# A change to a kernel

A Trainium2 kernel in raw Bass. Each change is traced through the code before it is run; then its result is given, and at the end why.

## The inputs

The reference program's inputs, by name, type and shape:

~~~text
x: float32 [4, 512, 256]
ctx_1024: float32 [4, 512, 256]
mask_Bx1x1xS2_if0: int32 [4, 1, 1, 512]
g_xattn: float32 [1]
g_ffn: float32 [1]
L0_xattn_wq: float32 [256, 256]
L0_xattn_bq: float32 [256]
L0_xattn_wk: float32 [256, 256]
L0_xattn_bk: float32 [256]
L0_xattn_wv: float32 [256, 256]
L0_xattn_bv: float32 [256]
L0_xattn_gqw: float32 [512, 1]
L0_xattn_gkw: float32 [512, 1]
L0_xattn_wo: float32 [256, 256]
L0_xattn_bo: float32 [256]
L0_ffn_Wq: float32 [256, 256]
L0_ffn_bq: float32 [256]
L0_ffn_Wk: float32 [256, 256]
L0_ffn_bk: float32 [256]
L0_ffn_Wv: float32 [256, 256]
L0_ffn_bv: float32 [256]
L0_ffn_Wo: float32 [256, 256]
L0_ffn_bo: float32 [256]
L0_ffn_router_w: float32 [256, 1]
L0_ffn_router_b: float32 [1]
L0_ffn_W1: float32 [4, 256, 1024]
L0_ffn_b1: float32 [4, 1024]
L0_ffn_W2: float32 [4, 1024, 256]
L0_ffn_b2: float32 [4, 256]
L0_ffn_ln1_g: float32 [256]
L0_ffn_ln1_b: float32 [256]
L0_ffn_ln2_g: float32 [256]
L0_ffn_ln2_b: float32 [256]
~~~

## The kernel

This version passes the check below. Parts that the changes do not touch are left out, as marked.

~~~python
import numpy as np
import concourse.bass as bass
from concourse import mybir
from contextlib import ExitStack
fp32 = mybir.dt.float32
fp32r = mybir.dt.float32r
int32 = mybir.dt.int32
uint32 = mybir.dt.uint32
ALU = mybir.AluOpType
ACT = mybir.ActivationFunctionType
AX = mybir.AxisListType
def gated_block_kernel(nc, x, ctx, g_xattn, g_ffn, wq, bq, wk, bk, wv, bv, gqw, gkw, wo, bo,
                       Wq, Bq, Wk, Bk, Wv, Bv, Wo, Bo, router_w, router_b, W1, b1, W2, b2,
                       ln1_g, ln1_b, ln2_g, ln2_b, out):
    B, S, D = x.shape
    H = 16
    DH = D // H
    E, _, F = W1.shape
    P = 128
    TT = S // P
    KD = D // P
    NT = B * TT
    NTOK = B * S
    NF = F // P
    EPS = 1e-5
# ... lines 26 to 28 left out
    SLOT = 256
    SA = SLOT // P
    MAXS = NTOK // SLOT + E - 1
    COLS = (MAXS + 1) * SA
    PAD = 2 * NTOK
    qk_dram = nc.dram_tensor("qk_dram", (4, 2, P, S), fp32, kind="Internal").ap()
    m_dram = nc.dram_tensor("m_dram", (2, 32, 4, 32), fp32, kind="Internal").ap()
    x1_dram = nc.dram_tensor("x1_dram", (NTOK, D), fp32, kind="Internal").ap()
    res_dram = nc.dram_tensor("res_dram", (NTOK, D), fp32, kind="Internal").ap()
    xf_dram = nc.dram_tensor("xf_dram", (NTOK, D), fp32, kind="Internal").ap()
    es = ExitStack()
    with es:
        def sb(name, shape, dt=fp32):
            return es.enter_context(nc.sbuf_tensor(name, shape, dt))
# ... lines 43 to 49 left out
        rows_bc = sb("rows_bc", [P, 9, D])
        BO, BO2, BV, G1, B1, RW, G2, B2, GRW = range(9)
        b1_col = sb("b1_col", [P, E * NF])
# ... lines 53 to 60 left out
        t_r = sb("t_r", [P, TT, D])
# ... lines 62 to 75 left out
        mv = [sb(f"mv{l}", [P, TT, 2]) for l in range(3)]
        var_eps = sb("var_eps", [P, TT])
        rstd = [sb(f"rstd{l}", [P, TT]) for l in range(3)]
# ... lines 79 to 81 left out
        keys = sb("keys", [P, NT])
        b2_bc = sb("b2_bc", [P, E, D])
        with ExitStack() as attention:
            def att(name, shape, dt=fp32):
                return attention.enter_context(nc.sbuf_tensor(name, shape, dt))
            W1_sb = att("W1_sb", [P, E * KD, F])
# ... lines 88 to 103 left out
        xin, cin = xc[:, 0:TT, :], xc[:, TT:2 * TT, :]
        xT, cT = xcT[:, 0:KD, :], xcT[:, KD:2 * KD, :]
        oT = oC[:, 0:KD, :]
        W2_sb = [xc, xcT[:, :, :].rearrange("p k (h d) -> p (k h) d", d=D), oC[:, :, :].rearrange("p k (h d) -> p (k h) d", d=D), w_first]
# ... lines 108 to 120 stand in the diff
        slot_x = sb("slot_x", [P, SA, D])
        slot_z = sb("slot_z", [P, SA, D])
# ... lines 123 to 140 stand in the diff
        pv = psum("pv", [P, 512])
        SEMS = {}
        def sems(names):
            return [SEMS.setdefault(n, sem(n)) for n in names.split()]
        x_loaded, c_loaded, w_loaded, W_loaded, gates_loaded = sems("x_loaded c_loaded w_loaded W_loaded gates_loaded")
        pool_ready, stack_ready, v1_ready, consts_ready, gates_ready = sems("pool_ready stack_ready v1_ready consts_ready gates_ready")
        bn_done, ve_done = sems("bn_done ve_done")
        mv_done, rstd_done = sems("mv_done0 mv_done1 mv_done2"), sems("rstd_done0 rstd_done1 rstd_done2")
        rg_done, xg_done, csum_done, g4_done, gk_done, t1_done, o_done, xb_done, x1_done, src_done, res_done = sems(
            "rg_done xg_done csum_done g4_done gk_done t1_done o_done xb_done x1_done src_done res_done")
        xT_full, cT_full, gv_full, Q_full, V_full, Y_full, sT_full, qk_full, v_full, O_full, A_full = sems(
            "xT_full cT_full gv_full Q_full V_full Y_full sT_full qk_full v_full O_full A_full")
        xT_done, cT_done, sT_done, hi_done, lo_done, v_done, max_done, mneg_done, mT_done = sems(
            "xT_done cT_done sT_done hi_done lo_done v_done max_done mneg_done mT_done")
        m_stored, x1_stored, res_stored, xf_stored, r_loaded = sems("m_stored x1_stored res_stored xf_stored r_loaded")
        m_loaded, qk_stored, stack_loaded = sems("m_loaded0 m_loaded1"), sems("qk_stored0 qk_stored1 qk_stored2 qk_stored3"), sems("stack0 stack1 stack2 stack3")
        sc_full, exp_done, pv_done, av_done, rec_done, an_done, aT_done = sems("sc_full exp_done pv_done av_done rec_done an_done aT_done")
# ... lines 158 to 174 stand in the diff
            return m // 16, m // 8 % 2, m // 2 % 4, 1 - m % 2
        def rows_of(c, n):
            return slice(64 * c, 64 * c + n)
# ... lines 178 to 187 left out
        VECTOR = {-103: (("x", 0),), -101: (("x", 1),), -100: (("x", 2),), -98: (("x", 3), ("x", TT)),
                  -93: (("scale", 0),), -92: (("scale", 1),), -91: (("scale", 2), ("scale", 3)), -88: (("cT", 0),), -86: (("cT", 1),), -81: (("gv", 0),),
                  -79: (("Q", 0),), -76: (("V", 0),), -73: (("Q", 1),), -71: (("V", 1),), -65: (("Y", 0),), -64: (("x1", 0),), -62: (("x1", 1),),
                  -63: (("Y", 1),), -61: (("x1", 2),), -60: (("x1", 3), ("x1", TT)), -56: (("src", 0), ("src", 1)), -54: (("src", 2), ("src", 3)),
                  -43: (("q", 0),), -40: (("q", 1),), -38: (("k", 0),), -35: (("k", 1),), -33: (("v", 0),), -31: (("v", 1),),
                  75: (("O", 0),), 76: (("r", 0),), 77: (("O", 1),), 78: (("r", 1),), 79: (("r", 2),), 80: (("r", 3), ("r", TT)),
                  81: (("dot", 0),), 83: (("dot", 1),), 86: (("dot", 2),), 96: (("dot", 3),), 111: (("xn", 0), ("xn", 1)), 113: (("xn", 2), ("xn", 3))}
        VECTOR.update({16 * g + 18 + i: ((part, g),) for g in range(G) for i, part in ((0, "av"), (1, "rec")) + (((4, "aT"),) if g % 2 else ())})
# ... lines 196 to 204 stand in the diff
        OVER = 7
        FIRST_PART = [("cT", 0), ("cT", 1), ("xT", 0), ("xT", 1), ("gv", 0), ("Q", 0), ("V", 0), ("Q", 1), ("V", 1), ("Y", 0), ("Y", 1)]
        LEAD = FIRST_PART + [("sT", 0), ("sT", 1), ("q", 0), ("q", 1), ("k", 0), ("k", 1), ("v", 0), ("v", 1)]
        def at(table, u):
            return [(b, table[u - b * UNITS]) for b in range(B) if u - b * UNITS in table and (b > 0 or u >= -8)]
        def side_bank(task, i):
            return 1 if task in ("gv", "V") else 0 if task == "Q" else i % 2
        def wait(eng, s, value):
            if isinstance(value, int) and value <= 0:
                return
            eng.wait_ge(s, value)
# ... lines 216 to 220 left out
        def sp_program(sp):
# ... lines 222 to 271 left out
            for t in range(2):
                for hh in range(HG):
                    for gg in range(2):
# ... lines 275 to 277 left out
                        sp.dma_start(w_sb["Wo"][r:r + DH, t, :], Wo[h * DH:(h + 1) * DH, :]).then_inc(W_loaded, 16)
            load_batch(1)
            for side_of, js in (("q", (0, 1)), ("k", (2, 3))):
                for j in js:
                    store_qk(0, j)
                sp.wait_ge(stack_ready, 1)
                load_stack(0, 0, side_of)
# ... lines 285 to 291 stand in the diff
                                 (Q_full, B * 2), (V_full, B * 2), (Y_full, B * 2)):
                        sp.wait_ge(s, v)
# ... lines 294 to 300 stand in the diff
                        load_batch(b)
                    elif what == "store":
                        store_qk(b, i)
                    elif what == "stack":
                        if b > 0:
                            load_stack(b, i)
                    elif what == "maxima":
                        move_maxima(b, i)
                if u in FIRST_LAYERS:
# ... lines 310 to 315 stand in the diff
            pool.wait_ge(pool_ready, 2)
            nc.gpsimd.affine_select(out=ident[:, :], in_=ident[:, :], compare_op=ALU.not_equal, fill=1.0,
                                    base=0, pattern=[[-1, P]], channel_multiplier=1).then_inc(pool_ready, 1)
            steps = [0]
            def rsqrt(b, l):
                steps[0] += 1
                pool.wait_ge(mv_done[l], b * TT + TT)
                nc.gpsimd.tensor_scalar(var_eps[:, :], mv[l][:, :, 1], EPS, None, ALU.add).then_inc(ve_done, 1)
                pool.wait_ge(ve_done, steps[0])
                nc.gpsimd.tensor_tensor(rstd[l][:, :], var_eps[:, :], mhalf[:, :], ALU.pow).then_inc(rstd_done[l], 1)
# ... lines 326 to 328 left out
            def scale(b):
                rsqrt(b, 0)
                nc.gpsimd.tensor_tensor(rg[:, :], rstd[0][:, :], gqw_col[:, :], ALU.mult).then_inc(rg_done, 1)
            def bias(b):
                pool.wait_ge(xg_done, b * TT + TT)
                if b == 0:
                    pool.wait_ge(consts_ready, CONSTS)
                for t in range(TT):
# ... lines 337 to 342 stand in the diff
                for t in range(TT):
                    nc.gpsimd.tensor_tensor(t_a[:, t, :], t_a[:, t, :], rows_bc[:, BO2, :], ALU.add).then_inc(res_done, 1)
                pool.wait_ge(res_done, b * TT + TT)
                pool.dma_start(token_rows(res_dram, b), t_a[:, :, :]).then_inc(res_stored, 16)
                if b == 0:
                    load_residual(0)
            def load_residual(b):
                pool.wait_ge(res_stored, b * 16 + 16)
                pool.dma_start(t_r[:, :, :], token_rows(res_dram, b)).then_inc(r_loaded, 16)
# ... lines 352 to 354 left out
            def ffn_input(b):
                for t in range(TT):
                    pool.wait_ge(xn_done, b * TT + t + 1)
                    nc.gpsimd.tensor_tensor(t_r[:, t, :], t_r[:, t, :], rows_bc[:, G1, :], ALU.mult).then_inc(xfm_done, 1)
                for t in range(TT):
                    pool.wait_ge(xfm_done, b * TT + t + 1)
                    nc.gpsimd.tensor_tensor(t_r[:, t, :], t_r[:, t, :], rows_bc[:, B1, :], ALU.add).then_inc(xf_done, 1)
                pool.wait_ge(xf_done, b * TT + TT)
                pool.dma_start(token_rows(xf_dram, b), t_r[:, :, :]).then_inc(xf_stored, 16)
                if b < B - 1:
                    pool.wait_ge(xf_stored, b * 16 + 16)
                    load_residual(b + 1)
            nc.gpsimd.memset(KS[:, :, :].bitcast(fp32), 1.0).then_inc(stack_ready, 1)
            pool.wait_ge(stack_ready, 1)
            pool.wait_ge(gates_loaded, 48)
            pool.wait_ge(pool_ready, 3)
# ... lines 371 to 387 stand in the diff
                nc.gpsimd.tensor_tensor(an[:, :, g % 2, :], av_v[:, :, 0:DH], rec[:, :].unsqueeze(2).broadcast_to([P, S // 32, DH]), ALU.mult).then_inc(an_done, 1)
            for u in range(BEGIN, END + OVER):
                for b, what in at(GPSIMD, u):
                    if what[0] == "an":
                        normalised(b, what[1])
                    if what == "ln0":
                        scale(b)
                    elif what == "bias":
# ... lines 396 to 411 stand in the diff
            nc.scalar.activation(tg[:, :], gates[:, :], ACT.Tanh).then_inc(gates_ready, 1)
            def side_work(task, i, b):
                bank = side[side_bank(task, i)]
                if task == "xT":
                    act.wait_ge(xT_full, b * 2 + i + 1)
                    nc.scalar.activation(xT[:, i, :], bank[:, :], ACT.Identity, accum_out=xsum[:, i:i + 1]).then_inc(xT_done, 1)
                elif task == "cT":
                    act.wait_ge(cT_full, b * 2 + i + 1)
                    nc.scalar.activation(cT[:, i, :], bank[:, :], ACT.Identity).then_inc(cT_done, 1)
                elif task == "sT":
                    act.wait_ge(sT_full, b * 2 + i + 1)
                    nc.scalar.activation(srcT[:, i, :], bank[:, :], ACT.Identity).then_inc(sT_done, 1)
                elif task in "qk":
                    j = i + 2 * (task == "k")
                    act.wait_ge(qk_full, b * 4 + j + 1)
                    wait(act, qk_stored[j], b * 16)
                    nc.scalar.activation(HL[:, j, 0, :], bank[:, :], ACT.Identity, bias=cols[:, 3 + j // 2, i:i + 1]).then_inc(hi_done, 1)
# ... lines 429 to 442 left out
        def dve_program(dve):
# ... lines 444 to 583 left out
            for task, i in LEAD:
# ... lines 585 to 589 left out
                if (task, i) == ("Y", 1):
                    for t in range(TT + 1):
                        side_work("x1", t, 0)
                    for t in range(TT):
                        side_work("src", t, 0)
            for u in range(BEGIN, END + OVER):
                if 0 <= u + AHEAD < END:
                    row_maximum(u + AHEAD)
# ... lines 598 to 608 stand in the diff
            before_side = [None, None]
            def transposes(bank, src, c, full):
                for t in range(TT):
                    last = nc.tensor.transpose(bank[:, t * P:(t + 1) * P], src[:, t, c * P:(c + 1) * P], ident[:, :])
                last.then_inc(full, 1)
            def features_out(bank, w, c, src, k, full):
                last = nc.tensor.matmul(bank[:, :], w[:, k, c * P:(c + 1) * P], src[:, k, :], start=(k == 0), stop=(k == KD - 1))
                if k == KD - 1:
                    last.then_inc(full, 1)
            def tokens_out(bank, w, j, src, tt, full):
                t = 2 * j + tt
                for k in range(KD):
                    last = nc.tensor.matmul(bank[:, tt * D:(tt + 1) * D], src[:, k, t * P:(t + 1) * P], w[:, k, :], start=(k == 0), stop=(k == KD - 1))
                if tt == 1:
                    last.then_inc(full, 1)
            def side_work(task, i, half, b):
                bank = side[side_bank(task, i)]
                if half == 0:
                    if before_side[side_bank(task, i)]:
                        wait(pe, *before_side[side_bank(task, i)])
                    before_side[side_bank(task, i)] = release(task, i, b)
                if task == "xT":
                    pe.wait_ge(xg_done, b * TT + TT)
                    transposes(bank, t_a, i, xT_full)
                elif task == "cT":
                    pe.wait_ge(c_loaded, b * 16 + 16)
                    transposes(bank, cin, i, cT_full)
                elif task == "gv":
                    pe.wait_ge(xT_done, b * 2 + 2)
                    pe.wait_ge(csum_done, b * 2 + 2)
                    for a, (w, s) in enumerate((("wq", xsum), ("wk", csum))):
                        for c in range(KD):
                            for k in range(KD):
                                last = nc.tensor.matmul(bank[:, a * KD + c:a * KD + c + 1], w_sb[w][:, k, c * P:(c + 1) * P], s[:, k:k + 1], start=(k == 0), stop=(k == KD - 1))
                    last.then_inc(gv_full, 1)
                elif task == "Q":
                    features_out(bank, w_sb["wq"], i, xT, half, Q_full)
                elif task == "V":
                    features_out(bank, w_sb["wv"], i, cT, half, V_full)
                elif task == "Y":
                    pe.wait_ge(o_done, b * 2 + 2)
                    tokens_out(bank, w_sb["wo"], i, oT, half, Y_full)
                elif task == "sT":
                    pe.wait_ge(src_done, b * TT + TT)
                    transposes(bank, t_a, i, sT_full)
                elif task in "qk":
                    pe.wait_ge(sT_done, b * 2 + 2)
                    features_out(bank, w_sb["W" + task], i, srcT, half, qk_full)
                elif task == "v":
                    tokens_out(bank, w_sb["Wv"], i, srcT, half, v_full)
                elif task == "O":
                    pe.wait_ge(aT_done, b * 2 + 2)
                    tokens_out(bank, w_sb["Wo"], i, aT, half, O_full)
# ... lines 662 to 675 left out
            def weighted_values(r):
# ... lines 677 to 682 left out
                for hh in range(HG):
                    pair, c = pair_of(g % G, hh)
                    last = nc.tensor.matmul(pv[32 * hh:32 * hh + 32, :], V1[b % 2][:, kc, 8 * c + pair, :],
# ... lines 686 to 697 left out
            for u in range(BEGIN, END + OVER):
# ... lines 699 to 707 left out
                for b, (task, i, half) in at(BLOCKS, u):
                    side_work(task, i, half, b)
            for i in range(2):
                for half in range(2):
                    side_work("O", i, half, B - 1)
            tail_pe(pe)
        hid_bank = [bank[:, 0:SLOT] for bank in (sc[0], sc[1], amax[2], side[1])]
        PARTS = ((0, 0), (1, 0), (0, 1))
# ... lines 716 to 751 stand in the diff
                pool.sem_inc(pool_passed, 1)
                for a in range(SA):
                    nc.gpsimd.indirect_dma_start(out_rows, bass.IndirectOffsetOnAxis(ap=ids_now[:, a:a + 1], axis=0), slot_z[:, a, :], None,
                                                 bounds_check=NTOK - 1, oob_is_err=False).then_inc(out_stored, 16)
            def sent(n):
                pool.wait_ge(out_stored, (n + 1) * 16 * SA)
# ... lines 758 to 768 stand in the diff
                    pool.wait_ge(xb_ready, i + 2)
                    pool.sem_inc(pool_passed, 1)
# ... lines 771 to 776 stand in the diff
                    send(i)
                    load_rows(slot_x1, x1_dram, load_now, slot_x1_loaded)
                    sent(i)
# ... lines 780 to 794 stand in the diff
            act.wait_ge(ends_ready, 1)
            act.sem_inc(hid_done, 4)
            def x_high(n):
                act.wait_ge(slot_T, n + 1)
                nc.scalar.activation(slot_xT[:, 0, :, :].rearrange("p k n -> p (k n)"), side[0][:, :], ACT.Identity).then_inc(slot_xh, 1)
            x_high(0)
            for e, first, end in expert_slots(act):
                with act.Fori(first, end) as i:
                    for f in range(NF):
# ... lines 804 to 810 stand in the diff
            dve.wait_ge(dot_done, B * (TT + 2))
            dve.wait_ge(bn_done, B * 3 * TT)
            step = [0]
            def link(ins):
                step[0] += 1
                ins.then_inc(route_step, 1)
                dve.wait_ge(route_step, step[0])
# ... lines 818 to 865 stand in the diff
                nc.vector.tensor_tensor(slot_xT[:, 1, :, :].rearrange("p k n -> p (k n)"), side[0][:, :], slot_xT[:, 0, :, :].bitcast(fp32).rearrange("p k n -> p (k n)"), ALU.subtract).then_inc(slot_xT_done, 1)
# ... lines 867 to 889 stand in the diff
                    nc.vector.tensor_scalar(slot_z[:, a, :], slot_z[:, a, :], mv[0][:, a, 0:1], rstd[0][:, a:a + 1], ALU.subtract, ALU.mult).then_inc(z_step, 1)
# ... lines 891 to 923 stand in the diff
            pe.wait_ge(ends_ready, 1)
            pe.sem_inc(y_full, 1)
            def transpose_x(n):
                pe.wait_ge(slot_x_loaded, (n + 1) * 16 * SA)
                for k in range(KD):
                    for a in range(SA):
                        last = nc.tensor.transpose(side[0][:, k * SLOT + a * P:k * SLOT + (a + 1) * P], slot_x[:, a, k * P:(k + 1) * P], ident[:, :])
                last.then_inc(slot_T, 1)
            def up(e, i, f):
# ... lines 933 to 940 stand in the diff
                if f == 0:
# ... lines 942 to 955 stand in the diff
                        up(e, i, f)
                        if f >= 4:
                            down(e, i, f - 4)
                    transpose_x(i + 1)
                    for f in range(NF - 4, NF):
                        down(e, i, f)
            pe.wait_ge(slot_free, end + 2)
            pe.wait_ge(slot_x_loaded, (end + 1) * 16 * SA)
# ... lines 964 to 998 left out
~~~

## The check

Each version is built for the chip and then run in the instruction-level simulator with its race detector on. The run must end, and the outputs must be finite and agree with the reference within bounds. A version can fail by a data race, a semaphore race, a deadlock, NaN or inf, wrong values, a read of memory that it has not written, or a refusal by the build. The simulator fills memory that was never written with NaN and refuses most reads of bytes that still belong to an earlier tile.

## Change 1, to the kernel above

~~~diff
--- before.py
+++ after.py
@@ -108,13 +108,16 @@
         hid = t_a[:, :, :].rearrange("p t d -> p (t d)").rearrange("p (r f n) -> p r f n", r=2, f=2)
         W1_lo = sb("W1_lo", [P, E * KD, F], fp32r)
         W2_lo = sb("W2_lo", [P, E * NF, D], fp32r)
-        W1_hi = sb("W1_hi", [P, E * KD, F], fp32r)
-        hid_lo, hid_hi = sb("hid_lo", [P, NF, SLOT], fp32r), sb("hid_hi", [P, NF, SLOT], fp32r)
+        W1_hi = [sb(f"W1_hi{e}", [P, KD, F], fp32r) for e in range(1, E)]
+        hid_hi, hid_lo = sb("hid_hi", [P, NF, SLOT], fp32r), sb("hid_lo", [P, NF, SLOT], fp32r)
         lo_hot = hid_hi[:, :, :].rearrange("p f n -> p (f n)").rearrange("p (t n) -> p t n", n=P)
+        W1_hi.insert(0, sb("W1_hi0", [P, KD, F], fp32r))
         slot_xT = sb("slot_xT", [P, 2, KD, SLOT], fp32r)
-        W2_hi = sb("W2_hi", [P, E * NF, D], fp32r)
+        W2_hi = [sb(f"W2_hi{e}", [P, NF, D], fp32r) for e in range(E)]
         before = sb("before", [P, P])
         ones = sb("ones", [P, P])
+        expert_id = sb("expert_id", [P, E])
+        not_first = sb("not_first", [P, E, NT])
         thresholds = sb("thresholds", [P, NTOK // SLOT])
         lo_is, hi_is = sb("lo_is", [P, P]), sb("hi_is", [P, COLS])
         token_id = sb("token_id", [P, NT])
@@ -123,18 +126,17 @@
         slot_xb = sb("slot_xb", [P, SA, D])
         slot_x1 = sb("slot_x1", [P, SA, D])
         hi_hot = sb("hi_hot", [P, 2, NT, COLS], fp32r)
-        lo_f, hi_f = sb("lo_f", [P, NT]), sb("hi_f", [P, NT])
-        ids_f, load_f = sb("ids_f", [P, COLS]), sb("load_f", [P, COLS])
+        hi_f = sb("hi_f", [P, NT])
         ids, load_ids = sb("ids", [P, COLS], int32), sb("load_ids", [P, COLS], int32)
         ids_now, load_now, load_next_ids = sb("ids_now", [P, SA], int32), sb("load_now", [P, SA], int32), sb("load_next_ids", [P, SA], int32)
         r_int, r_int2 = sb("r_int", [P, NT], int32), sb("r_int2", [P, NT], int32)
-        r_f = sb("r_f", [P, 4, NT])
+        r_f = sb("r_f", [P, NT])
         onehot, upto, place = sb("onehot", [P, E, NT]), sb("upto", [P, E, NT]), sb("place", [P, E, NT])
-        counts = sb("counts", [P, 2, E, NT])
         n_over = sb("n_over", [P, E, NTOK // SLOT])
         n_slots, ends, base = sb("n_slots", [P, E]), sb("ends", [P, E]), sb("base", [P, E])
         ends_i = sb("ends_i", [P, E], int32)
-        pos_f, pos_i = sb("pos_f", [P, NT]), sb("pos_i", [P, NT], int32)
+        pos_f = sb("pos_f", [P, NT])
+        pos_i, lo_i = sb("pos_i", [P, NT], int32), sb("lo_i", [P, NT], int32)
         out_rows = out.rearrange("b s d -> (b s) d")
         amax = [psum(f"amax{i}", [P, 512]) for i in range(3)]
         sc, side = [[psum(f"{n}{i}", [P, 512]) for i in range(2)] for n in ("sc", "side")]
@@ -158,17 +160,18 @@
         r_done, dot_done, xn_done, xfm_done, xf_done, keys_ready = sems("r_done dot_done xn_done xfm_done xf_done keys_ready")
         w2_loaded, route_step, onehot_done, counts_full, ends_ready, tok_id = sems(
             "w2_loaded route_step onehot_done counts_full ends_ready tok_id")
-        slot_x_loaded, slot_x1_loaded, slot_ids, slot_free, xb_ready, x1_ready, slot_out, out_stored, slot_T, slot_xh, slot_xT_done = sems(
-            "slot_x_loaded slot_x1_loaded slot_ids slot_free xb_ready x1_ready slot_out out_stored slot_T slot_xh slot_xT_done")
+        slot_x_loaded, slot_x1_loaded, slot_ids, slot_free, xb_ready, slot_out, out_stored, slot_T, slot_xh, slot_xT_done = sems(
+            "slot_x_loaded slot_x1_loaded slot_ids slot_free xb_ready slot_out out_stored slot_T slot_xh slot_xT_done")
         hot_done, ids_full, ids_ready = sems("hot_done ids_full ids_ready")
-        hid_full, hid_done, hid_high, hid_split, slot_mv, slot_ve, slot_rstd, z_step, y_full, y_free, w_high, w_split_dve, w_split_pool, x0_ready = sems(
-            "hid_full hid_done hid_high hid_split slot_mv slot_ve slot_rstd z_step y_full y_free w_high w_split_dve w_split_pool x0_ready")
+        hid_full, hid_done, hid_split, slot_mv, slot_ve, slot_rstd, z_step, y_full, y_free, w_high, w_split_dve, x0_ready, w_early, xg1_done, x1b_done, early_split, xf_last = sems(
+            "hid_full hid_done hid_split slot_mv slot_ve slot_rstd z_step y_full y_free w_high w_split_dve x0_ready w_early xg1_done x1b_done early_split xf_last")
         av_v = av[:, :].rearrange("p (n d) -> p n d", d=32)
-        pool_passed, = sems("pool_passed")
+        pool_passed, dve_passed = sems("pool_passed dve_passed")
         W_LOADS, W_LOADS2 = 2 + 5 + 8 + 1 + 4, 3 + 16
         CONSTS = 12
-        POOL_CONSTS = 4
-        W2_LOADS = E * KD + 2 * E + 2
+        POOL_CONSTS = 6
+        EARLY_LOADS, W2_LOADS = KD + 2 * 2, (E - 1) * KD + 2 * (E - 2) + 2
+        TOK_CONSTS = 6
         def pair_of(g, hh):
             return 2 * g + hh // 2, hh % 2
         def maximum_of(m):
@@ -196,9 +199,11 @@
         QUEUE = {-117: ("load", 0), -42: ("store", 0), -39: ("store", 1), -37: ("store", 2), -34: ("store", 3),
                  -31: ("stack", 0), -22: ("stack", 1), -10: ("stack", 2), 2: ("stack", 3)}
         QUEUE.update({16 * g - 8: ("maxima", g) for g in range(G)})
-        GPSIMD = {-98: "ln0", -90: "bias", -59: "ln1", -47: "residual", 80: "ln2", 113: "xf"}
+        GPSIMD = {-98: "ln0", -90: "bias", -59: "ln1", -53: "x1", -47: "residual", 80: "ln2", 113: "xf"}
         GPSIMD.update({16 * g + 20: ("an", g) for g in range(G)})
         FIRST_LAYERS = {14 + 14 * i: i for i in range(E * KD)}
+        EARLY = [(w, part) for w in (0, 1, 3) for part in range(2)]
+        SPLITS = {202 + 4 * i: i for i in range(2 * 3)}
         SECOND_LAYERS = {144 + 10 * i: i for i in range(2 * E)}
         BEGIN = -54
         END = B * UNITS
@@ -285,7 +290,7 @@
             for g in range(1, G):
                 load_stack(0, g)
             def load_first(e, k):
-                sp.dma_start(W1_sb[:, e * KD + k, :], W1[e, k * P:(k + 1) * P, :]).then_inc(w2_loaded, 16)
+                sp.dma_start(W1_sb[:, e * KD + k, :], W1[e, k * P:(k + 1) * P, :]).then_inc(w_early if e < 1 else w2_loaded, 16)
             def load_second(e, half):
                 if e == 0 and half == 0:
                     for s, v in ((x1_stored, B * 16), (src_done, B * TT), (cT_full, B * 2), (t1_done, B * 2), (csum_done, B * 2),
@@ -294,7 +299,7 @@
                     sp.dma_start(b1_col[:, :], b1.rearrange("e (f p) -> p (e f)", p=P), allow_slow_non_contiguous=True).then_inc(w2_loaded, 16)
                     sp.dma_start(b2_bc[:, :, :], b2.partition_broadcast(P)).then_inc(w2_loaded, 16)
                 n = NF // 2
-                sp.dma_start(W2_sb[e][:, half * n:(half + 1) * n, :], W2[e, half * n * P:(half + 1) * n * P, :].rearrange("(k p) d -> p k d", p=P)).then_inc(w2_loaded, 16)
+                sp.dma_start(W2_sb[e][:, half * n:(half + 1) * n, :], W2[e, half * n * P:(half + 1) * n * P, :].rearrange("(k p) d -> p k d", p=P)).then_inc(w_early if e < 2 else w2_loaded, 16)
             for u in range(BEGIN, END):
                 for b, (what, i) in at(QUEUE, u):
                     if what == "load" and b > 1:
@@ -310,6 +315,8 @@
                     load_first(FIRST_LAYERS[u] // KD, FIRST_LAYERS[u] % KD)
                 if u in SECOND_LAYERS:
                     load_second(SECOND_LAYERS[u] // 2, SECOND_LAYERS[u] % 2)
+            sp.wait_ge(xf_done, B * TT)
+            sp.dma_start(xf_dram[(B - 1) * S:B * S, :].rearrange("(t p) d -> p t d", p=P), t_r[:, :, :]).then_inc(xf_last, 16)
         def pool_program(pool):
             nc.gpsimd.memset(ident[:, :], 0.0).then_inc(pool_ready, 1)
             nc.gpsimd.memset(mhalf[:, :], -0.5).then_inc(pool_ready, 1)
@@ -337,6 +344,11 @@
                     nc.gpsimd.tensor_tensor(xin[:, t, :], xin[:, t, :], rows_bc[:, BO, :], ALU.add).then_inc(xb_done, 1)
             def src_scale(b):
                 rsqrt(b, 1)
+            def store_x1(b):
+                for t in range(TT):
+                    pool.wait_ge(src_done, b * TT + t + 1)
+                    nc.gpsimd.tensor_tensor(xin[:, t, :], xin[:, t, :], rows_bc[:, B2, :], ALU.add).then_inc(x1b_done, 1)
+                pool.wait_ge(x1b_done, b * TT + TT)
                 pool.dma_start(token_rows(x1_dram, b), xin[:, :, :]).then_inc(x1_stored, 16)
             def residual(b):
                 pool.wait_ge(sT_full, b * 2 + 2)
@@ -371,17 +383,31 @@
             scale(0)
             bias(0)
             src_scale(0)
+            store_x1(0)
             residual(0)
+            def split_early(w, part):
+                n = (KD, NF)[w % 2] // 2
+                whole, high, low = [t[:, part * n:(part + 1) * n, :] for t in expert_weights(w)]
+                if (w, part) == EARLY[0][:2]:
+                    pool.wait_ge(w_early, EARLY_LOADS * 16)
+                    pool.wait_ge(pv_done, (B - 1) * 16)
+                    for j in range(4):
+                        pool.wait_ge(qk_stored[j], B * 16)
+                nc.gpsimd.tensor_copy(high, whole).then_inc(early_split, 1)
+                pool.wait_ge(early_split, 2 * EARLY.index((w, part)) + 1)
+                nc.gpsimd.tensor_tensor(low, whole, high.bitcast(fp32), ALU.subtract).then_inc(early_split, 1)
             def routing_constants():
-                pool.wait_ge(pv_done, B * 16)
+                pool.wait_ge(sc_full, END)
                 for t, pattern, base_id, per_row in ((thresholds, [[SLOT, NTOK // SLOT]], 0, 0), (lo_is, [[1, P]], 0, 0),
-                                                     (hi_is, [[P, COLS]], 0, 0), (token_id, [[P, NT]], -PAD, 1)):
+                                                     (hi_is, [[P, COLS]], 0, 0), (token_id, [[P, NT]], -PAD, 1), (expert_id, [[1, E]], 0, 0)):
                     nc.gpsimd.iota(t[:, :], pattern, base=base_id, channel_multiplier=per_row, allow_small_or_imprecise_dtypes=True).then_inc(tok_id, 1)
                 nc.gpsimd.memset(ones[:, :], 1.0).then_inc(pool_ready, 1)
+                nc.gpsimd.memset(before[:, :], 0.0).then_inc(pool_ready, 1)
+                nc.gpsimd.memset(not_first[:, :, :], 1.0).then_inc(pool_ready, 1)
                 pool.wait_ge(pool_ready, POOL_CONSTS)
-                nc.gpsimd.affine_select(out=before[:, :], in_=ones[:, :], compare_op=ALU.is_gt, fill=0.0,
+                nc.gpsimd.memset(not_first[:, :, 0], 0.0).then_inc(pool_ready, 1)
+                nc.gpsimd.affine_select(out=before[:, :], in_=before[:, :], compare_op=ALU.is_gt, fill=-1.0,
                                         base=0, pattern=[[1, P]], channel_multiplier=-1).then_inc(tok_id, 1)
-                pool.wait_ge(tok_id, 5)
             def normalised(b, g):
                 pool.wait_ge(rec_done, b * G + g + 1)
                 wait(pool, aT_done, b * 2 + g // 2)
@@ -396,16 +422,18 @@
                         bias(b)
                     elif what == "ln1":
                         src_scale(b)
+                    elif what == "x1":
+                        store_x1(b)
                     elif what == "residual":
                         residual(b)
                     elif what == "ln2":
                         ffn_scale(b)
                     elif what == "xf":
                         ffn_input(b)
+                if u in SPLITS:
+                    split_early(*EARLY[SPLITS[u]])
             routing_constants()
-            split_weights(pool, nc.gpsimd, w_split_pool, (2,))
             ffn_scale(B - 1)
-            ffn_input(B - 1)
             tail_pool(pool)
         def act_program(act):
             act.wait_ge(gates_loaded, 48)
@@ -598,11 +626,13 @@
                 for b, tasks in at(VECTOR, u):
                     for task, i in tasks:
                         side_work(task, i, b)
-            split_weights(dve, nc.vector, w_split_dve, (0, 1))
+            split_weights(dve, nc.vector, w_split_dve, (2,))
             side_work("O", 0, B - 1)
+            side_work("r", 0, B - 1)
+            side_work("r", 1, B - 1)
             side_work("O", 1, B - 1)
-            for task, n in (("r", TT + 1), ("dot", TT), ("xn", TT)):
-                for t in range(n):
+            for task, tiles in (("r", range(2, TT + 1)), ("dot", range(TT))):
+                for t in tiles:
                     side_work(task, t, B - 1)
             tail_dve(dve)
         def pe_program(pe):
@@ -716,36 +746,36 @@
         def expert_weights(w):
             e = w // 2
             if w % 2 == 0:
-                return [t[:, e * KD:(e + 1) * KD, :] for t in (W1_sb, W1_hi, W1_lo)]
-            return [W2_sb[e][:, :, :]] + [t[:, e * NF:(e + 1) * NF, :] for t in (W2_hi, W2_lo)]
+                return [W1_sb[:, e * KD:(e + 1) * KD, :], W1_hi[e][:, :, :], W1_lo[:, e * KD:(e + 1) * KD, :]]
+            return [W2_sb[e][:, :, :], W2_hi[e][:, :, :], W2_lo[:, e * NF:(e + 1) * NF, :]]
         def expert_slots(eng):
             first = 0
             for e in range(E):
                 end = eng.value_load(ends_i[0:1, e:e + 1], min_val=e + 1, max_val=MAXS - (E - 1 - e))
                 yield e, first, end
                 first = end
+        LATE = (2, 4, 5, 6, 7)
         def split_weights(eng, ops, done, which):
             for w in which:
                 whole, high, low = expert_weights(w)
-                eng.wait_ge(w_high, w + 1)
+                eng.wait_ge(w_high, LATE.index(w) + 1)
                 ops.tensor_tensor(low, whole, high.bitcast(fp32), ALU.subtract).then_inc(done, 1)
         def tail_pool(pool):
             def load_rows(to, dram, at, s):
                 for a in range(SA):
                     nc.gpsimd.indirect_dma_start(to[:, a, :], None, dram, bass.IndirectOffsetOnAxis(ap=at[:, a:a + 1], axis=0)).then_inc(s, 16)
-            split_weights(pool, nc.gpsimd, w_split_pool, (3, 4))
+            nc.gpsimd.iota(ids_now[:, :], [[0, SA]], base=PAD, channel_multiplier=0).then_inc(x0_ready, 1)
             pool.wait_ge(x1_stored, B * 16)
-            pool.wait_ge(xf_stored, B * 16)
+            pool.wait_ge(xf_stored, (B - 1) * 16)
+            pool.wait_ge(xf_last, 16)
             pool.wait_ge(ids_ready, 2)
             load_rows(slot_x, xf_dram, load_ids, slot_x_loaded)
-            nc.gpsimd.iota(ids_now[:, :], [[0, SA]], base=PAD, channel_multiplier=0).then_inc(xb_ready, 1)
-            nc.gpsimd.memset(slot_x1[:, :, :], 0.0).then_inc(x1_ready, 1)
+            load_rows(slot_x1, x1_dram, load_ids, slot_x1_loaded)
             pool.sem_inc(slot_free, 1)
+            pool.wait_ge(x0_ready, 1)
             def finish(n):
-                pool.wait_ge(slot_mv, n * SA + SA)
+                pool.wait_ge(slot_ve, n + 1)
                 pool.sem_inc(pool_passed, 1)
-                nc.gpsimd.tensor_scalar(var_eps[:, 0:SA], mv[0][:, 0:SA, 1], EPS, None, ALU.add).then_inc(slot_ve, 1)
-                pool.wait_ge(slot_ve, n + 1)
                 nc.gpsimd.tensor_tensor(rstd[0][:, 0:SA], var_eps[:, 0:SA], mhalf[:, 0:SA], ALU.pow).then_inc(slot_rstd, 1)
             def send(n):
                 pool.wait_ge(slot_out, n * SA + SA)
@@ -758,11 +788,6 @@
                 pool.sem_inc(slot_free, 1)
             for e, first, end in expert_slots(pool):
                 with pool.Fori(first, end) as i:
-                    finish(i)
-                    pool.wait_ge(y_free, i + 1)
-                    pool.sem_inc(pool_passed, 1)
-                    pool.wait_ge(slot_x_loaded, (i + 1) * 16 * SA)
-                    nc.gpsimd.tensor_tensor(slot_xb[:, :, :], slot_x[:, :, :], b2_bc[:, e:e + 1, :].broadcast_to([P, SA, D]), ALU.add).then_inc(xb_ready, 1)
                     nc.gpsimd.tensor_copy(load_next_ids[:, :], load_ids[:, bass.ds(i * SA + SA, SA)]).then_inc(slot_ids, 1)
                     pool.wait_ge(slot_ids, i * 3 + 1)
                     pool.sem_inc(pool_passed, 1)
@@ -771,6 +796,7 @@
                     pool.wait_ge(slot_T, i + 1)
                     pool.sem_inc(pool_passed, 1)
                     load_rows(slot_x, xf_dram, load_next_ids, slot_x_loaded)
+                    finish(i)
                     nc.gpsimd.tensor_copy(load_now[:, :], load_ids[:, bass.ds(i * SA, SA)]).then_inc(slot_ids, 1)
                     pool.wait_ge(slot_ids, i * 3 + 2)
                     pool.sem_inc(pool_passed, 1)
@@ -780,15 +806,13 @@
                     nc.gpsimd.tensor_copy(ids_now[:, :], ids[:, bass.ds(i * SA, SA)]).then_inc(slot_ids, 1)
                     pool.wait_ge(slot_ids, i * 3 + 3)
                     pool.sem_inc(pool_passed, 1)
-                    pool.wait_ge(slot_x1_loaded, (i + 1) * 16 * SA)
-                    nc.gpsimd.tensor_tensor(slot_x1[:, :, :], slot_x1[:, :, :], rows_bc[:, B2:B2 + 1, :].broadcast_to([P, SA, D]), ALU.add).then_inc(x1_ready, 1)
             finish(end)
             send(end)
             sent(end)
         def tail_act(act):
             act.wait_ge(w2_loaded, W2_LOADS * 16)
             act.wait_ge(pv_done, B * 16)
-            for w in range(2 * E):
+            for w in LATE:
                 whole, high, low = expert_weights(w)
                 nc.scalar.activation(high, whole, ACT.Identity).then_inc(w_high, 1)
             act.wait_ge(res_stored, B * 16)
@@ -804,7 +828,9 @@
                         q = f // 2
                         act.wait_ge(hid_full, i * NF + f + 1)
                         act.wait_ge(hid_split, i * (NF // 2) + q + 1)
-                        nc.scalar.activation(hid[:, q % 2, f % 2, :], hid_bank[f % 4], ACT.Relu, bias=b1_col[:, e * NF + f:e * NF + f + 1]).then_inc(hid_done, 1)
+                        bias = b1_col[:, e * NF + f:e * NF + f + 1]
+                        nc.scalar.activation(hid[:, q % 2, f % 2, :], hid_bank[f % 4], ACT.Relu, bias=bias)
+                        nc.scalar.activation(hid_hi[:, f, :], hid_bank[f % 4], ACT.Relu, bias=bias).then_inc(hid_done, 1)
                     x_high(i + 1)
         def tail_dve(dve):
             dve.wait_ge(keys_ready, B)
@@ -818,48 +844,50 @@
             link(nc.vector.scalar_tensor_tensor(keys[:, :], means[:, :], gsum[:, 2:3], dots[:, :], ALU.mult, ALU.subtract))
             link(nc.vector.scalar_tensor_tensor(keys[:, :], keys[:, :], -1.0, rstds[:, :], ALU.mult, ALU.mult))
             link(nc.vector.tensor_scalar(keys[:, :], keys[:, :], gsum[:, 3:4], None, ALU.add))
-            dve.wait_ge(tok_id, 5)
+            dve.wait_ge(tok_id, TOK_CONSTS)
+            dve.wait_ge(pool_ready, POOL_CONSTS + 1)
             link(nc.vector.tensor_copy(r_int[:, :], keys[:, :]))
-            link(nc.vector.tensor_copy(r_f[:, 0, :], r_int[:, :]))
-            link(nc.vector.tensor_tensor(r_f[:, 1, :], r_f[:, 0, :], keys[:, :], ALU.is_gt))
-            link(nc.vector.tensor_tensor(r_f[:, 2, :], r_f[:, 0, :], r_f[:, 1, :], ALU.subtract))
-            link(nc.vector.tensor_copy(r_int[:, :], r_f[:, 2, :]))
-            link(nc.vector.tensor_scalar(r_int2[:, :], r_int[:, :], E - 1, None, ALU.bitwise_and))
-            link(nc.vector.tensor_copy(r_f[:, 3, :], r_int2[:, :]))
-            for e in range(E):
-                nc.vector.tensor_scalar(onehot[:, e, :], r_f[:, 3, :], float(e), None, ALU.is_equal).then_inc(onehot_done, 1)
+            link(nc.vector.tensor_tensor(r_f[:, :], r_int[:, :], keys[:, :], ALU.is_gt))
+            link(nc.vector.tensor_tensor(r_int2[:, :], r_int[:, :], r_f[:, :], ALU.subtract))
+            link(nc.vector.tensor_scalar(r_int[:, :], r_int2[:, :], E - 1, None, ALU.bitwise_and))
+            nc.vector.tensor_tensor(onehot[:, :, :], r_int[:, :].unsqueeze(1).broadcast_to([P, E, NT]), expert_id[:, :].unsqueeze(2).broadcast_to([P, E, NT]), ALU.is_equal).then_inc(onehot_done, 1)
+            for t in range(TT):
+                nc.vector.scalar_tensor_tensor(t_r[:, t, :], t_r[:, t, :], mv[2][:, t, 0:1], rows_bc[:, G1, :], ALU.subtract, ALU.mult).then_inc(xg1_done, 1)
             dve.wait_ge(counts_full, 1)
-            link(nc.vector.tensor_copy(counts[:, :, :, :].rearrange("p a e t -> p (a e t)"), pv[:, 0:2 * E * NT]))
-            for e in range(E):
-                link(nc.vector.tensor_tensor_scan(upto[:, e, :], ones[:, 0:NT], counts[:, 1, e, :], 0.0, ALU.mult, ALU.add))
-            for e in range(E):
-                link(nc.vector.tensor_scalar(n_over[:, e, :], thresholds[:, :], upto[:, e, NT - 1:NT], None, ALU.is_lt))
+            count = pv[:, E * NT:2 * E * NT].rearrange("p (e t) -> p e t", e=E)
+            link(nc.vector.tensor_tensor_scan(upto[:, :, :].rearrange("p e t -> p (e t)"), not_first[:, :, :].rearrange("p e t -> p (e t)"), pv[:, E * NT:2 * E * NT], 0.0, ALU.mult, ALU.add))
+            link(nc.vector.tensor_tensor(n_over[:, :, :], thresholds[:, :].unsqueeze(1).broadcast_to([P, E, NTOK // SLOT]), upto[:, :, NT - 1:NT].broadcast_to([P, E, NTOK // SLOT]), ALU.is_lt))
             link(nc.vector.reduce_sum(n_slots[:, :], n_over[:, :, :], AX.X))
             link(nc.vector.tensor_scalar(n_slots[:, :], n_slots[:, :], 1.0, None, ALU.max))
             link(nc.vector.tensor_tensor_scan(ends[:, :], ones[:, 0:E], n_slots[:, :], 0.0, ALU.mult, ALU.add))
             nc.vector.tensor_copy(ends_i[:, :], ends[:, :]).then_inc(ends_ready, 1)
+            nc.vector.tensor_tensor(place[:, :, :], upto[:, :, :], pv[:, 0:E * NT].rearrange("p (e t) -> p e t", e=E), ALU.add).then_inc(route_step, 1)
+            step[0] += 1
             link(nc.vector.tensor_tensor(base[:, :], ends[:, :], n_slots[:, :], ALU.subtract))
-            link(nc.vector.tensor_scalar(base[:, :], base[:, :], float(SLOT), None, ALU.mult))
-            link(nc.vector.tensor_tensor(place[:, :, :], upto[:, :, :], counts[:, 1, :, :], ALU.subtract))
-            link(nc.vector.tensor_tensor(place[:, :, :], place[:, :, :], counts[:, 0, :, :], ALU.add))
-            link(nc.vector.tensor_tensor(place[:, :, :], place[:, :, :], base[:, :].unsqueeze(2).broadcast_to([P, E, NT]), ALU.add))
+            link(nc.vector.scalar_tensor_tensor(place[:, :, :], base[:, :].unsqueeze(2).broadcast_to([P, E, NT]), float(SLOT), place[:, :, :], ALU.mult, ALU.add))
             link(nc.vector.tensor_tensor(place[:, :, :], place[:, :, :], onehot[:, :, :], ALU.mult))
             link(nc.vector.reduce_sum(pos_f[:, :], place[:, :, :].rearrange("p e t -> p t e"), AX.X))
             link(nc.vector.tensor_copy(pos_i[:, :], pos_f[:, :]))
-            link(nc.vector.tensor_scalar(r_int[:, :], pos_i[:, :], P - 1, None, ALU.bitwise_and))
-            link(nc.vector.tensor_copy(lo_f[:, :], r_int[:, :]))
-            link(nc.vector.tensor_tensor(hi_f[:, :], pos_f[:, :], lo_f[:, :], ALU.subtract))
-            link(nc.vector.tensor_tensor(hi_hot[:, 0, :, :], hi_is[:, :].unsqueeze(1).broadcast_to([P, NT, COLS]), hi_f[:, :].unsqueeze(2).broadcast_to([P, NT, COLS]), ALU.is_equal))
+            link(nc.vector.tensor_scalar(lo_i[:, :], pos_i[:, :], P - 1, None, ALU.bitwise_and))
+            link(nc.vector.tensor_tensor(hi_f[:, :], pos_f[:, :], lo_i[:, :], ALU.subtract))
+            nc.vector.tensor_tensor(hi_hot[:, 0, :, :], hi_is[:, :].unsqueeze(1).broadcast_to([P, NT, COLS]), hi_f[:, :].unsqueeze(2).broadcast_to([P, NT, COLS]), ALU.is_equal).then_inc(hot_done, 1)
+            def low_hot(t):
+                nc.vector.tensor_tensor(lo_hot[:, t:t + 4, :], lo_is[:, :].unsqueeze(1).broadcast_to([P, 4, P]), lo_i[:, t:t + 4].unsqueeze(2).broadcast_to([P, 4, P]), ALU.is_equal).then_inc(hot_done, 1)
+            low_hot(0)
+            dve.wait_ge(hot_done, 1)
             nc.vector.tensor_tensor(hi_hot[:, 1, :, :], hi_hot[:, 0, :, :].bitcast(fp32), token_id[:, :].unsqueeze(2).broadcast_to([P, NT, COLS]), ALU.mult).then_inc(hot_done, 1)
-            nc.vector.tensor_tensor(lo_hot[:, :, :], lo_is[:, :].unsqueeze(1).broadcast_to([P, NT, P]), lo_f[:, :].unsqueeze(2).broadcast_to([P, NT, P]), ALU.is_equal).then_inc(hot_done, 1)
-            split_weights(dve, nc.vector, w_split_dve, (5, 6, 7))
+            dve.wait_ge(rstd_done[2], B)
+            dve.wait_ge(xg1_done, TT)
+            for t in range(TT):
+                nc.vector.scalar_tensor_tensor(t_r[:, t, :], t_r[:, t, :], rstd[2][:, t:t + 1], rows_bc[:, B1, :], ALU.mult, ALU.add).then_inc(xf_done, 1)
+                if t > 0:
+                    low_hot(4 * t)
             dve.wait_ge(ids_full, 1)
-            link(nc.vector.tensor_scalar(ids_f[:, :], pv[:, 0:COLS], float(PAD), None, ALU.add))
-            link(nc.vector.tensor_scalar(load_f[:, :], ids_f[:, :], float(NTOK - 1), None, ALU.min))
-            nc.vector.tensor_copy(load_ids[:, :], load_f[:, :]).then_inc(ids_ready, 1)
-            nc.vector.tensor_copy(ids[:, :], ids_f[:, :]).then_inc(ids_ready, 1)
+            nc.vector.tensor_scalar(load_ids[:, :], pv[:, 0:COLS], float(PAD), float(NTOK - 1), ALU.add, ALU.min).then_inc(ids_ready, 1)
+            nc.vector.tensor_scalar(ids[:, :], pv[:, 0:COLS], float(PAD), None, ALU.add).then_inc(ids_ready, 1)
+            nc.vector.memset(slot_xb[:, :, :], 0.0).then_inc(x0_ready, 1)
+            split_weights(dve, nc.vector, w_split_dve, (4, 5, 6, 7))
             dve.wait_ge(w2_loaded, W2_LOADS * 16)
-            dve.wait_ge(ends_ready, 1)
             dve.sem_inc(hid_split, 2)
             def x_low(n):
                 dve.wait_ge(slot_xh, n + 1)
@@ -867,23 +895,28 @@
             def split_hidden(i, q):
                 dve.wait_ge(hid_done, i * NF + 2 * q + 2 + 4)
                 high, low = [h[:, 2 * q:2 * q + 2, :] for h in (hid_hi, hid_lo)]
-                nc.vector.tensor_copy(high, hid[:, q % 2, :, :]).then_inc(hid_high, 1)
-                dve.wait_ge(hid_high, i * (NF // 2) + q + 1)
                 nc.vector.tensor_tensor(low, hid[:, q % 2, :, :], high.bitcast(fp32), ALU.subtract).then_inc(hid_split, 1)
-            def residual_stats(n):
+            def residual(n):
                 dve.wait_ge(xb_ready, n + 1)
                 dve.wait_ge(slot_free, n + 1)
                 dve.wait_ge(y_full, n + 1)
                 nc.vector.tensor_tensor(slot_z[:, 0, :], amax[0][:, 0:D], slot_xb[:, 0, :], ALU.add).then_inc(z_step, 1)
                 nc.vector.tensor_tensor(slot_z[:, 1, :], amax[1][:, 0:D], slot_xb[:, 1, :], ALU.add).then_inc(y_free, 1)
-                dve.wait_ge(z_step, n * 8 + 1)
                 dve.wait_ge(y_free, n + 1)
+                dve.sem_inc(z_step, 1)
+            def add_bias(e, n):
+                dve.wait_ge(slot_x_loaded, (n + 1) * 16 * SA)
+                nc.vector.tensor_tensor(slot_xb[:, :, :], slot_x[:, :, :], b2_bc[:, e:e + 1, :].broadcast_to([P, SA, D]), ALU.add).then_inc(xb_ready, 1)
+            def slot_stats(n):
                 for a in range(SA):
+                    dve.wait_ge(z_step, n * 8 + 2)
                     nc.vector.bn_stats(stats[:, a, :], slot_z[:, a, :]).then_inc(z_step, 1)
-                dve.wait_ge(z_step, n * 8 + 3)
-                dve.sem_inc(z_step, 1)
+                dve.wait_ge(z_step, n * 8 + 4)
+                dve.sem_inc(dve_passed, 1)
                 for a in range(SA):
                     nc.vector.bn_aggr(mv[0][:, a, :], stats[:, a, :]).then_inc(slot_mv, 1)
+                dve.wait_ge(slot_mv, n * SA + SA)
+                nc.vector.tensor_scalar(var_eps[:, 0:SA], mv[0][:, 0:SA, 1], EPS, None, ALU.add).then_inc(slot_ve, 1)
             def layernorm(n):
                 dve.wait_ge(slot_rstd, n + 1)
                 for a in range(SA):
@@ -891,33 +924,36 @@
                 for a in range(SA):
                     dve.wait_ge(z_step, n * 8 + 5 + a)
                     nc.vector.tensor_tensor(slot_z[:, a, :], slot_z[:, a, :], rows_bc[:, G2, :], ALU.mult).then_inc(z_step, 1)
-                dve.wait_ge(x1_ready, n + 1)
+                dve.wait_ge(slot_x1_loaded, (n + 1) * 16 * SA)
                 for a in range(SA):
                     dve.wait_ge(z_step, n * 8 + 7 + a)
                     nc.vector.tensor_tensor(slot_z[:, a, :], slot_z[:, a, :], slot_x1[:, a, :], ALU.add).then_inc(slot_out, 1)
-            nc.vector.memset(slot_xb[:, :, :], 0.0).then_inc(x0_ready, 1)
-            dve.wait_ge(x0_ready, 1)
             x_low(0)
+            dve.wait_ge(x0_ready, 2)
+            dve.sem_inc(xb_ready, 1)
             for e, first, end in expert_slots(dve):
                 with dve.Fori(first, end) as i:
-                    residual_stats(i)
+                    residual(i)
+                    add_bias(e, i)
                     split_hidden(i, 0)
+                    slot_stats(i)
                     split_hidden(i, 1)
                     layernorm(i)
                     split_hidden(i, 2)
                     split_hidden(i, 3)
                     x_low(i + 1)
-            residual_stats(end)
+            residual(end)
+            slot_stats(end)
             layernorm(end)
         def tail_pe(pe):
-            pe.wait_ge(tok_id, 5)
-            pe.wait_ge(onehot_done, E)
+            pe.wait_ge(tok_id, TOK_CONSTS)
+            pe.wait_ge(onehot_done, 1)
             oh = onehot[:, :, :].rearrange("p e t -> p (e t)")
             nc.tensor.matmul(pv[:, 0:E * NT], before[:, :], oh, start=True, stop=True)
             nc.tensor.matmul(pv[:, E * NT:2 * E * NT], ones[:, :], oh, start=True, stop=True).then_inc(counts_full, 1)
-            pe.wait_ge(hot_done, 2)
-            pe.wait_ge(route_step, 8)
             for t in range(NT):
+                if t % 4 == 0:
+                    pe.wait_ge(hot_done, (3, 4, 5, 6)[t // 4])
                 last = nc.tensor.matmul(pv[:, 0:COLS], lo_hot[:, t, :], hi_hot[:, 1, t, :], start=(t == 0), stop=(t == NT - 1))
             last.then_inc(ids_full, 1)
             pe.wait_ge(w2_loaded, W2_LOADS * 16)
@@ -933,8 +969,8 @@
                 pe.wait_ge(hid_done, i * NF + f + 1)
                 steps = [(k, part) for k in range(KD) for part in PARTS]
                 for k, (xp, wp) in steps:
-                    w = (W1_hi, W1_lo)[wp]
-                    last = nc.tensor.matmul(hid_bank[f % 4], w[:, e * KD + k, f * P:(f + 1) * P], slot_xT[:, xp, k, :], start=((k, (xp, wp)) == steps[0]), stop=((k, (xp, wp)) == steps[-1]))
+                    w = (W1_hi[e][:, k, f * P:(f + 1) * P], W1_lo[:, e * KD + k, f * P:(f + 1) * P])[wp]
+                    last = nc.tensor.matmul(hid_bank[f % 4], w, slot_xT[:, xp, k, :], start=((k, (xp, wp)) == steps[0]), stop=((k, (xp, wp)) == steps[-1]))
                 last.then_inc(hid_full, 1)
             def down(e, i, f):
                 pe.wait_ge(hid_split, i * (NF // 2) + f // 2 + 3)
@@ -942,14 +978,14 @@
                     pe.wait_ge(y_free, i + 1)
                 for a in range(SA):
                     for xp, wp in PARTS:
-                        w = (W2_hi, W2_lo)[wp][:, e * NF + f, :]
+                        w = (W2_hi[e][:, f, :], W2_lo[:, e * NF + f, :])[wp]
                         last = nc.tensor.matmul(amax[a][:, 0:D], (hid_hi, hid_lo)[xp][:, f, a * P:(a + 1) * P], w, start=(f == 0 and (xp, wp) == PARTS[0]), stop=(f == NF - 1 and (xp, wp) == PARTS[-1]))
                 if f == NF - 1:
                     last.then_inc(y_full, 1)
             transpose_x(0)
             for e, first, end in expert_slots(pe):
-                for done, w in ((w_split_dve, (2, 2, 3, 5)[e]), (w_split_pool, (0, 2, 3, 3)[e])):
-                    wait(pe, done, w)
+                wait(pe, early_split, 2 * len(EARLY))
+                wait(pe, w_split_dve, (0, 1, 3, 5)[e])
                 with pe.Fori(first, end) as i:
                     pe.wait_ge(slot_xT_done, i + 1)
                     for f in range(NF):
~~~

### Trace

1. The hunks in order.
   - Buffers: `W1_hi` and `W2_hi` become lists. `hid_hi` and `hid_lo` swap places. `expert_id` and `not_first` are new. `lo_f`, `ids_f`, `load_f` and `counts` go, `r_f` shrinks, and `lo_i` is new.
   - Names: `x1_ready`, `hid_high` and `w_split_pool` go. `w_early`, `xg1_done`, `x1b_done`, `early_split`, `xf_last` and `dve_passed` come.
   - Counts and tables: `POOL_CONSTS` 6, `EARLY_LOADS`, `W2_LOADS`, `TOK_CONSTS` 6; `"x1"` at -53; `SPLITS` at 202 to 222.
   - SP: the weight loads are split over two semaphores, and the last `xf_dram` store moves to SP.
   - Pool: `store_x1` adds B2, `split_early` is new, and the routing constants change.
   - DVE, end of main: splits only w=2; order of `r` changes; no `xn` for the last batch.
   - Tails: `LATE` splits; pool sets `x0_ready`; the slot loop moves bias and variance work to DVE; ACT writes `hid_hi`; routing is folded; PE waits on `hot_done` 3 to 6.

2. Space. `expert_id` and `not_first` add about 272 bytes with E=4 and NT=16. `counts` alone returns 512, and the weight lists keep their sum. No growth. Which attention buffers the new order overlays depends on left-out lines, so no claim is made there.

3. Load counts. KD=2, E=4. `w_early` gets `load_first` for e=0 (2) and `load_second` for e=0,1 (4), so 6 = `EARLY_LOADS`. `w2_loaded` gets 6 + 4 + 2 = 12 = `W2_LOADS`. Both waits are for the total.

4. Does pool stall for ever at u=202? The early second-layer loads are issued by u=174. The first waits `x1_stored` at B*16. With four batches of 64 units, the last `store_x1` falls at 192-53=139, before 144, and its `src_done` comes from the DVE entry at -54. No cycle.

5. `store_x1` reads `rows_bc[:, B2, :]` much sooner than before. The load of that row and its wait are left out. `bias(0)` waits `consts_ready` at CONSTS first, but what that covers is not printed. Left open. `xin` itself is read by the `src` work first, ordered by `src_done`.

6. Routing algebra. `before` is 0 where j>p and -1 elsewhere, so its matmul gives minus the count at p>=j. `upto` plus that equals the old upto - total + strict count. `not_first` zeroes the scan state at each t=0, replacing four scans. Each scan or add has at most one PSUM input.

7. Constants. `pool_ready`: ident 1, mhalf 2, select 3, ones 4, before 5, not_first 6, wait 6, then 7; DVE waits 7. `tok_id`: five iotas plus one select = 6. Both complete.

8. May PE overwrite `pv[:, 0:COLS]` while DVE reads it? The read in `place` has its `route_step` counted by `step[0] += 1`, and the next `link` waits for both. `hot_done` reaches 3 only later, and PE waits 3 first. `hot_done` runs: hi 1, low_hot(0) 2, hi*token 3, then 4, 5, 6, all on DVE. Ordered.

9. `xf_done` now has two incrementing engines. Pool's own waits stop at (B-1)*TT=12. DVE increments only after `dve.wait_ge(rstd_done[2], B)`, which pool meets in `ffn_scale(B - 1)`, after its last `ffn_input` waited 12. So the first twelve are pool's on every schedule. SP waits 16, the total.

10. `ends_ready`: DVE dropped its wait before `value_load`. `x_low(0)` waits `slot_xh`, which ACT raises only after `act.wait_ge(ends_ready, 1)`. That closes it.

11. `hid_hi`: ACT writes column f after `hid_full` at i*8+f+1. PE raises it after all `down` of the previous slot, so the old reads are past. The first `activation` has no increment, but the second follows it on ScalarE, whose queue is strict FIFO according to the Trainium skill's page on PSUM. FIFO issue is named there and completion is not spelled out, so a small doubt remains about DVE's read of `hid`.
   `hid_done` keeps one increment per f: DVE at i=0, q=0 waits 6 = 4+2; at q=3, 12 = 4+8. `hid_split` preset 2 gives reuse of `hid[q%2]` only after q-2.

12. Weights per expert: w_split_dve 1 is w=2, 3 adds 4 and 5, and 5 adds 6 and 7. The tuple (0,1,3,5) matches. Experts 0 and w=3 rest on `early_split` 12 = 2*6.

13. Slot loop. `z_step` per slot: add 1, sem_inc 2, bn_stats 4, subtract 6, multiply 8, against waits +2, +4, +5, +6, +7, +8. `xb_ready`: 1 from the sem_inc, then one per `add_bias`, so pool's wait for i+2 is met after slot i. `slot_x1_loaded` has the initial load plus one per slot, against n+1. No cycle: `finish(i)` needs only `slot_stats(i)`, which needs `hid_done` of q=0, and that comes from PE and ACT.

14. `x0_ready` was raised by DVE alone. Now there are two increments:
   - pool: `nc.gpsimd.iota(ids_now[:, :], ...).then_inc(x0_ready, 1)`
   - DVE: `nc.vector.memset(slot_xb[:, :, :], 0.0).then_inc(x0_ready, 1)`

   There are two waits: `pool.wait_ge(x0_ready, 1)` and `dve.wait_ge(x0_ready, 2)`. The wait for 2 is the total and is sound. Can the wait for 1 be met by the wrong one?

15. Ordering of the memset against the iota. DVE reaches the memset after `ids_full`, which PE raises after `tok_id` and `hot_done`. DVE's last need from pool is `rstd_done[2]` at B, raised in `ffn_scale(B - 1)`, before `tail_pool`. Nothing DVE waits on comes after the iota. The iota waits on nothing of DVE at or after the memset either. So the two increments are unordered.

16. Pool then waits `x1_stored`, `xf_stored`, `xf_last` and `ids_ready` 2. The last comes from DVE just before the memset, so both increments may stand near pool's wait. A value of 1 may come from the memset while the iota is not proven complete; the Trainium skill's GPSIMD page says consecutive Pool instructions are no barrier between cores and that order comes from waiting on the producer's semaphore. The wait is meant to protect `ids_now`, read by the first `send`. In practice the iota will usually be long done, so values would be right, but the wait does not identify its increment. Step 9's pattern is closed by an ordering that this one lacks.

17. Weighing. The counts, routing algebra and slot loop close. Open are the unseen overlays, the B2 row load and ScalarE completion. The printed fault is the wait for 1 on `x0_ready`, with two unordered engines incrementing it. It is present in every run's ordering graph, not only on a rare schedule. The forecast is a semaphore race at that wait.

Verdict before the run: it fails with a semaphore race (chance of passing: 27 in 100).

### Result

The version failed with a semaphore race.

~~~text
SemaphoreRace: Pool (I-825) waits for semaphore $207 x0_ready >= 1, which can be met by Pool (I-805) (incremented it to 1) and also by DVE (I-3505) (incremented it to 2): on hardware the wait may pass after either.
~~~

## Trying a fix

Steps 14 to 16 found this fault: Pool (I-805) is the `iota` of `ids_now`, DVE (I-3505) the `memset` of `slot_xb`, and Pool (I-825) the wait on `x0_ready` for 1. The repair counts the `iota` alone: it gets its own semaphore, and DVE then waits for 1.

~~~diff
--- before.py
+++ after.py
@@ -167,5 +167,5 @@
             "hid_full hid_done hid_split slot_mv slot_ve slot_rstd z_step y_full y_free w_high w_split_dve x0_ready w_early xg1_done x1b_done early_split xf_last")
         av_v = av[:, :].rearrange("p (n d) -> p n d", d=32)
-        pool_passed, dve_passed = sems("pool_passed dve_passed")
+        pool_passed, dve_passed, now_ready = sems("pool_passed dve_passed now_ready")
         W_LOADS, W_LOADS2 = 2 + 5 + 8 + 1 + 4, 3 + 16
         CONSTS = 12
@@ -765,5 +765,5 @@
                 for a in range(SA):
                     nc.gpsimd.indirect_dma_start(to[:, a, :], None, dram, bass.IndirectOffsetOnAxis(ap=at[:, a:a + 1], axis=0)).then_inc(s, 16)
-            nc.gpsimd.iota(ids_now[:, :], [[0, SA]], base=PAD, channel_multiplier=0).then_inc(x0_ready, 1)
+            nc.gpsimd.iota(ids_now[:, :], [[0, SA]], base=PAD, channel_multiplier=0).then_inc(now_ready, 1)
             pool.wait_ge(x1_stored, B * 16)
             pool.wait_ge(xf_stored, (B - 1) * 16)
@@ -773,5 +773,5 @@
             load_rows(slot_x1, x1_dram, load_ids, slot_x1_loaded)
             pool.sem_inc(slot_free, 1)
-            pool.wait_ge(x0_ready, 1)
+            pool.wait_ge(now_ready, 1)
             def finish(n):
                 pool.wait_ge(slot_ve, n + 1)
@@ -930,5 +930,5 @@
                     nc.vector.tensor_tensor(slot_z[:, a, :], slot_z[:, a, :], slot_x1[:, a, :], ALU.add).then_inc(slot_out, 1)
             x_low(0)
-            dve.wait_ge(x0_ready, 2)
+            dve.wait_ge(x0_ready, 1)
             dve.sem_inc(xb_ready, 1)
             for e, first, end in expert_slots(dve):
~~~

Each of the two semaphores now has one increment and one wait for 1, so neither wait can be met by another instruction. DVE reads only `slot_xb` behind its wait and never `ids_now`, so it loses no ordering it needs. One more semaphore is used, with room likely. The remaining risk is a fault that this one hid, above all the early write of `ids_now` or another buffer over attention memory. Passing is the likelier outcome. Chance of passing: 77 in 100.

The patched version failed with a data race.

~~~text
RaceCondition: Single-core race (core 0)
WRITE(load_now) without proper synchronization with prior op READ(load_now) that updates slot_x1_loaded to 48, but this WRITE only waited on slot_x1_loaded >= 32.
Prior Instruction I-889 :  PL DMACopy out=[dt.float32@slot_x1_set:[[512, 128], [1, 256]]] in=[dt.float32@x1_dram_set:[[256, 2048], [1, 256]], dt.int32@load_now_set:[[2, 128], [1, 1]], R[Pool_last_index_887]] queue=qPoolDynamic mode=Copy oob_is_err=True cce_op=AluOpType.bypass single_packet=False ant_dge_precooked=False  update:S[slot_x1_loaded]+=16
Current Instruction I-870 :  PL TensorCopy out=[dt.int32@load_now_set:[[2, 128], [1, 2]]] in=[dt.int32@load_ids_set:R[Pool_tmp_873][[24, 128], [1, 2]]]  update:S[slot_ids]++1
~~~

### A second try, on top of the first

The first fault is gone, and another that it hid now shows. Pool's `tensor_copy` into `load_now` (I-870) may overwrite row numbers that the previous slot's gather into `slot_x1` (I-889) still reads. Two initial gathers raise `slot_x1_loaded` to 32, and slot 0's two raise it to 48 and 64, yet the copy of slot 1 has only a wait for 32 behind it. Change 1 moved the B2 add to `store_x1` and deleted Pool's end-of-slot wait with it. Before the copy of slot i, (i + 1) * 16 * SA increments were issued, so Pool must wait for that total there. Pool's wait on `slot_x_loaded` went the same way with `add_bias`; the copy into `load_next_ids` needs it back.

~~~diff
--- before.py
+++ after.py
@@ -789,4 +789,6 @@
             for e, first, end in expert_slots(pool):
                 with pool.Fori(first, end) as i:
+                    pool.wait_ge(slot_x_loaded, (i + 1) * 16 * SA)
+                    pool.sem_inc(pool_passed, 1)
                     nc.gpsimd.tensor_copy(load_next_ids[:, :], load_ids[:, bass.ds(i * SA + SA, SA)]).then_inc(slot_ids, 1)
                     pool.wait_ge(slot_ids, i * 3 + 1)
@@ -798,4 +800,6 @@
                     load_rows(slot_x, xf_dram, load_next_ids, slot_x_loaded)
                     finish(i)
+                    pool.wait_ge(slot_x1_loaded, (i + 1) * 16 * SA)
+                    pool.sem_inc(pool_passed, 1)
                     nc.gpsimd.tensor_copy(load_now[:, :], load_ids[:, bass.ds(i * SA, SA)]).then_inc(slot_ids, 1)
                     pool.wait_ge(slot_ids, i * 3 + 2)
~~~

Both waits ask for exactly the gathers that Pool has issued by then, 32 in slot 0 and 64 in slot 1, so all earlier reads of the row numbers are over and no later increment can stand in. Those gathers depend on nothing that Pool does afterwards, so no cycle arises. The extra increments go to `pool_passed`, which has no printed wait. A further hidden fault late in the slot loop or in its end remains the risk, but passing is likelier. Chance of passing: 82 in 100.

The patched version passed the check.

The run confirms separate counts for `ids_now` and `slot_xb`, and with the wait before `load_now` the patched version cures both reported faults; it was not run on a chip. "the copy into `load_next_ids` needs it back" is unproven. `sent` already waits for scatters issued after that gather, and the second run passed slot 1's copy into `load_next_ids` without a report before it stopped at `load_now`. The wait on `slot_x_loaded` likely adds more order than needed.

## Why change 1 failed

The rule for a wait for at least a count comes from the semaphore model. An increment that the wait does not count, but that can also meet it, is safe only when it is ordered after the wait or after the increments that the wait counts. The memset's increment is ordered after neither. Before the change, the iota raised `xb_ready` and the memset alone raised `x0_ready`.

The second rule concerns the gathers. A gather reads its row numbers from SBUF, so the buffer is free only when the gather's full count has arrived. The Trainium skill's DMA page says that only the full increment shows that all data has landed, and a wait for 32 says nothing of the gathers that raise the count to 64. Before the change, the wait at the end of each slot, there for the B2 add, also protected `load_now`.

A chip would likely be unharmed by the first pair (not run). Before `send(0)`, Pool also waits on `slot_ids` for later copies. A core starts the next instruction after finishing its share of the last, and completion needs all eight cores. Those waits therefore cover the iota.

The trace in hindsight. The forecast was right about the first failure, and steps 14 to 16 decided it. Step 15's "Nothing DVE waits on comes after the iota" is too wide: `residual` waits `slot_free`, which Pool raises after the iota, and the wait for 2 on `x0_ready` counts the iota itself. The sentence holds up to the memset.

Step 17's claim that the slot loop closes is false, as the second run showed. Step 13 counted `slot_x1_loaded` against the reader of `slot_x1` but missed the reuse of `load_now`. `finish(1)` needs only `slot_stats(1)`, while slot 0's gathers are awaited only in `layernorm(1)`, at 2*16*SA.

Step 5 and step 2's overlays rested on left-out lines, and the pass settles them only for the simulator.

To carry over. When a semaphore gains an increment from a second engine, test every wait below the new total for which increment can meet it. When a wait on a load is removed, also check the reuse of the index buffer which that load reads.
